# A change to a kernel

A Trainium2 kernel in Tile for eight cores. Each change is traced through the code before it is run; then its result is given, and at the end why.

## The inputs

From the reference program:

~~~python
kernel_name = 'mk_adj_preln_d1_adj_r2_890202'
_drawn_inputs = setup_float32
def setup_float32(seed: int=0):
    np.random.seed(seed)
    _w = jnp.asarray
    def _rec_inputs():
        import jax
        import jax.numpy as jnp
        _gk = jax.random.key(0)
        x = -0.0005207 + 1.001 * jax.random.normal(jax.random.fold_in(_gk, 1), (8192, 128), jnp.float32)
        _a = jax.random.bernoulli(jax.random.fold_in(_gk, 2), 0.000976562, (8192, 8192))
        _a = jnp.logical_or(_a, jnp.swapaxes(_a, -1, -2))
        _a = jnp.logical_or(_a, jnp.eye(8192, dtype=bool))
        _af = _a.astype(jnp.float32)
        _af = _af * jax.random.uniform(jax.random.fold_in(_gk, 3), (8192, 8192), jnp.float32, 0.05, 1)
        adj = _af
        return (x, adj)
    x, adj = _rec_inputs()
    def _L0_gnn_setup():
        import jax, jax.numpy as jnp
        import numpy as np
        N = 8192
        IN_DIM = 128
        OUT_DIM = 128
        def _message(X, A, W):
            deg = jnp.sum(A, axis=1, keepdims=True)
            A_norm = A / jnp.where(deg > 0, deg, 1.0)
            return A_norm @ X @ W
        key = jax.random.key(0)
        k1, k2, k3, k4 = jax.random.split(key, 4)
        X = jax.random.normal(k1, (N, IN_DIM), dtype=jnp.float32)
        A = jax.random.uniform(k2, (N, N), dtype=jnp.float32)
        W_in = jax.random.normal(k3, (IN_DIM, OUT_DIM), dtype=jnp.float32) / np.sqrt(IN_DIM)
        W_out = jax.random.normal(k4, (IN_DIM, OUT_DIM), dtype=jnp.float32) / np.sqrt(IN_DIM)
        return {'X': X, 'A': A, 'W_in': W_in, 'W_out': W_out}
    _L0_gnn_all = _L0_gnn_setup()
    _L0_gnn_in = {k: v for k, v in _L0_gnn_all.items() if k in ('W_in', 'W_out')}
    del _L0_gnn_all
    return {'x': x, 'adj': adj, 'L0_gnn_W_in': _L0_gnn_in['W_in'], 'L0_gnn_W_out': _L0_gnn_in['W_out']}
def setup_float32(seed=0):
    import zlib
    import numpy as np
    out = dict(_drawn_inputs(seed))
    spreads = {}
    factors = {}
    for name, (base, spread) in spreads.items():
        noise = np.random.default_rng([zlib.crc32(name.encode()), seed]).standard_normal(out[name].shape)
        drawn = base * np.exp(spread * noise) if base else spread * noise
        out[name] = jnp.asarray(drawn.astype(out[name].dtype))
    for name, factor in factors.items():
        out[name] = (out[name] * factor).astype(out[name].dtype)
    return out
def setup_inputs():
    return {k: jnp.asarray(v).astype(jnp.bfloat16) for k, v in setup_float32(0).items()}
~~~

## The kernel

This version passes the check below.

~~~python
import concourse.bass as bass
import concourse.tile as tile
from concourse import mybir
from concourse.masks import make_identity
from concourse.replica_groups import get_cc_xor_peer_info
from contextlib import ExitStack
FP32 = mybir.dt.float32
BF16 = mybir.dt.bfloat16
U32 = mybir.dt.uint32
ALU = mybir.AluOpType
ACTF = mybir.ActivationFunctionType
GROUPS = [list(range(8))]
EPS = 1e-5
W = 130
RING = 6
def input_shard_spec():
    return {}
def kernel(tc, ins, outs):
    nc = tc.nc
    x, adj = ins["x"], ins["adj"]
    w_in, w_out = ins["L0_gnn_W_in"], ins["L0_gnn_W_out"]
    out = outs[0]
    with ExitStack() as es:
        const = es.enter_context(tc.tile_pool(name="const", bufs=1))
        lpool = es.enter_context(tc.tile_pool(name="lpool", bufs=RING))
        tpool = es.enter_context(tc.tile_pool(name="tpool", bufs=2))
        spool = es.enter_context(tc.tile_pool(name="spool", bufs=3))
        zpool = es.enter_context(tc.tile_pool(name="zpool", bufs=2))
        ps = es.enter_context(
            tc.tile_pool(name="ps", bufs=1, space=bass.MemoryType.PSUM)
        )
        pid = nc.sync.partition_id()
        xs = const.tile([128, 4, 256], BF16, name="xs")
        xv = x[:, :].rearrange("(g k c q s) d -> c k g q (s d)", g=4, k=4, c=8, s=2)
        def load_x(eng, core, k):
            return eng.dma_start(
                out=xs[:, k, :],
                in_=xv[bass.ds(core, 1), k, :, :, :].rearrange("o g q e -> (o g) q e"),
            )
        wi = const.tile([128, 128], BF16, name="wi")
        wo = const.tile([128, 128], BF16, name="wo")
        epst = const.tile([128, 1], FP32, name="epst")
        nc.gpsimd.memset(epst[:], EPS)
        warm = const.tile([128, 1], FP32, name="warm")
        load_x(nc.sync, pid, 0)
        nc.scalar.activation(warm[:], epst[:], ACTF.Sqrt)
        av = adj[:, :].rearrange(
            "(a t c r s) (g k j) -> c t k g r s a j", a=4, t=4, c=8, s=2, g=4, k=4
        )
        lt = {}
        def load(kp, t2, behind=None):
            t = lpool.tile([128, 2, 4, 512], BF16, name="lt")
            lt[kp, t2] = t
            for g in range(4):
                last = nc.sync.dma_start(
                    out=t[32 * g : 32 * g + 32, :, :, :],
                    in_=av[bass.ds(pid, 1), t2, kp, g, :, :, :, :].rearrange(
                        "o r s a j -> (o r) s a j"
                    ),
                )
                if behind is not None:
                    follow(last, behind, "the first exchange goes ahead of the loads")
                    behind = None
        gran = [(kp, t2) for kp in range(4) for t2 in range(4)]
        load(*gran[0])
        load_x(nc.sync, pid, 1)
        load(*gran[1])
        idle = const.tile([128, 512], BF16, name="idle")
        nc.vector.memset(idle[:], 0.0)
        def keep_warm(n):
            pw = ps.tile([128, 512], FP32, name="z3")
            for _ in range(n):
                nc.tensor.matmul(
                    pw[:], lhsT=idle[:, 0:128], rhs=idle[:], start=True, stop=True
                )
        keep_warm(10)
        ident = const.tile([128, 128], BF16, name="ident")
        make_identity(nc, ident[:])
        sel = const.tile([128, 2, 4, 32], BF16, name="sel")
        for a in range(2):
            rows = slice(64 * a, 64 * a + 64)
            nc.gpsimd.tensor_copy(
                sel[rows, :, :, :],
                ident[rows, rows]
                .rearrange("p (j r) -> p j r", j=2)[:, :, None, :]
                .to_broadcast([64, 2, 4, 32]),
            )
        nc.gpsimd.dma_start(out=wi[:], in_=w_in[:, :])
        gall = const.tile([128, 4, 8, 2 * W], BF16, name="gall")
        zrecv = [const.tile([128, 8, 256], BF16, name=f"zrecv{k}") for k in range(4)]
        oall = const.tile([128, 4, 8, 256], BF16, name="oall")
        cs012 = const.tile([128, 8, 3, 2], FP32, name="cs012")
        cs3 = const.tile([128, 8, 2, 2], FP32, name="cs3")
        crecv012 = const.tile([128, 8, 3, 2], FP32, name="crecv012")
        crecv3 = const.tile([128, 8, 2, 2], FP32, name="crecv3")
        cc = es.enter_context(
            tc.collective(
                replica_groups=GROUPS,
                shared_outs=[gall[:], *[z[:] for z in zrecv], oall[:], crecv012[:], crecv3[:]],
                sems=14,
            )
        )
        st = const.tile([128, 8, 6], FP32, name="st")
        mv = const.tile([128, 8, 2], FP32, name="mv")
        rstd = const.tile([128, 8], FP32, name="rstd")
        hh = spool.tile([128, 2, 8, 128], BF16, name="scr")
        hn, hT = hh[:, 0, :, :], hh[:, 1, :, :]
        h4 = const.tile([128, 4, 8, 128], BF16, name="h4")
        gmine = const.tile([128, 4, 2, W], BF16, name="gmine")
        nc.gpsimd.memset(gmine[:, :, :, 128:130], 1.0)
        def stats(kp):
            for t in (2 * kp, 2 * kp + 1):
                d0 = 128 * (t % 2)
                nc.vector.bn_stats(st[:, t, :], xs[:, kp, d0 : d0 + 128])
            for t in (2 * kp, 2 * kp + 1):
                nc.vector.bn_aggr(mv[:, t, :], st[:, t, :])
        def root(t0, t1):
            return nc.scalar.activation(
                rstd[:, t0:t1], mv[:, t0:t1, 1], ACTF.Sqrt, bias=epst[:]
            )
        def recip(t0, t1):
            return nc.vector.reciprocal(rstd[:, t0:t1], rstd[:, t0:t1])
        def scale(kp, eng):
            for t in (2 * kp, 2 * kp + 1):
                d0 = 128 * (t % 2)
                last = eng.tensor_scalar(
                    hn[:, t, :],
                    xs[:, kp, d0 : d0 + 128],
                    mv[:, t, 0:1],
                    rstd[:, t : t + 1],
                    op0=ALU.subtract,
                    op1=ALU.mult,
                )
            return last
        pts, phs, pgs = {}, {}, {}
        def turn(kps, bank):
            pts[kps] = ps.tile([128, 2 * len(kps), 128], BF16, name=bank)
            for n, kp in enumerate(kps):
                for s in range(2):
                    nc.tensor.transpose(
                        pts[kps][:, 2 * n + s, :], hn[:, 2 * kp + s, :], ident[:]
                    )
        def spread(kp, banks):
            for half in range(2):
                phs[kp, half] = ps.tile([128, 2, 256], FP32, name=banks[half])
            for j in range(2):
                for half in range(2):
                    rows = slice(64 * half, 64 * half + 64)
                    nc.tensor.matmul(
                        phs[kp, half][:, j, :],
                        lhsT=sel[rows, j, :, :].rearrange("p g r -> p (g r)"),
                        rhs=hn[rows, 2 * kp : 2 * kp + 2, :].rearrange(
                            "p t d -> p (t d)"
                        ),
                        start=True,
                        stop=True,
                        tile_position=(64 * half, 0),
                    )
        def keep_columns(kps):
            nc.scalar.activation(
                hT[:, 2 * kps[0] : 2 * kps[-1] + 2, :], pts[kps][:], ACTF.Relu
            )
        def keep_rows(kp, a2, on_dve=False):
            dst = h4[:, 2 * a2 : 2 * a2 + 2, 2 * kp : 2 * kp + 2, :].rearrange(
                "p a t d -> p a (t d)"
            )
            if on_dve:
                nc.vector.tensor_scalar(dst, phs[kp, a2][:], 0.0, None, op0=ALU.max)
            else:
                nc.scalar.activation(dst, phs[kp, a2][:], ACTF.Relu)
        def project(kps, bank):
            pgs[kps] = ps.tile([128, len(kps), 2, 128], FP32, name=bank)
            for n, kp in enumerate(kps):
                for s in range(2):
                    nc.tensor.matmul(
                        pgs[kps][:, n, s, :],
                        lhsT=hT[:, 2 * kp + s, :],
                        rhs=wi[:],
                        start=True,
                        stop=True,
                    )
        def keep_projected(kps):
            nc.scalar.copy(
                gmine[:, kps[0] : kps[-1] + 1, :, 0:128], pgs[kps][:]
            )
        def follow(later, earlier, reason):
            tc.add_manual_dep(
                later.ins,
                earlier.ins.name,
                mybir.DependencyInfo(
                    mybir.DependencyClass.Sync, mybir.DependencyReason.DATA
                ),
                reason=reason,
            )
        def send_g(kp, behind=None):
            inc = cc.remote_dma_broadcast_einops(
                gall[:, kp, :, :],
                gmine[:, kp, :, :].rearrange("p s w -> p (s w)"),
                remote_sem=cc.sems[kp],
                repeat="R p f -> S p R f",
            )
            if behind is not None:
                follow(cc.last_trigger, behind, "the first loads go ahead of the exchange")
            cc.wait_inc(cc.sems[kp], inc, acquire=[gall[:, kp, :, :]])
        zb = {}
        tt = {}
        zs = {}
        yb = [None] * 3
        junk_a = const.tile([128, 1024], BF16, name="junk_a")
        junk_v = [const.tile([128, 512], BF16, name=f"junk_v{i}") for i in range(2)]
        xo = const.tile([128, 8, 128], FP32, name="xo")
        slot_of = {0: (2, 0), 1: (2, 1), 2: (0, 0), 3: (0, 1), 4: (1, 0), 5: (1, 1), 6: (0, 2), 7: (1, 2)}
        def y_of(i):
            bank, slot = slot_of[i]
            return yb[bank][:, slot, :]
        def do_z(kp, t2, ss=(0, 1)):
            if t2 == 0 and ss[0] == 0:
                zb[kp] = [ps.tile([128, 512], FP32, name=f"z{g}") for g in range(4)]
                zs[kp] = zpool.tile([128, 8, 256], BF16, name="zs")
            for s in ss:
                for a in range(4):
                    for g in range(4):
                        nc.tensor.matmul(
                            zb[kp][g][:],
                            lhsT=h4[32 * g : 32 * g + 32, a, 2 * t2 + s, :],
                            rhs=lt[kp, t2][32 * g : 32 * g + 32, s, a, :],
                            start=(t2 == 0 and s == 0 and a == 0),
                            stop=(t2 == 3 and s == 1 and a == 3),
                            tile_position=(32 * g, 0),
                        )
        def evac_z(kp):
            for g in range(4):
                dst = zs[kp][:, :, 64 * g : 64 * g + 64]
                src = zb[kp][g][:].rearrange("p (c j) -> p c j", c=8)
                if kp == 3 and g % 2 == 0:
                    nc.vector.tensor_copy(dst, src)
                else:
                    nc.scalar.copy(dst, src)
        def do_t(kp, t2):
            if t2 == 0:
                tt[kp] = tpool.tile([128, 8, 1024, 2], BF16, name="tt")
            src = (
                lt[kp, t2][:]
                .rearrange("p s a j -> p (s a j)")
                .bitcast(U32)
                .rearrange("p (a b c) -> p b a c", a=8, b=8)
            )
            dst = (
                tt[kp][:]
                .rearrange("p b i s -> p (b i s)")
                .bitcast(U32)
                .rearrange("p (b t a r) -> p t b a r", b=8, t=4, a=8)
            )
            for b in range(0, 8, 4):
                done = nc.vector.transpose(dst[:, t2, b : b + 4, :, :], src[:, b : b + 4, :, :])
            return done
        halved = {}
        def sum_at(kp, b, s, h):
            return cs012[:, b, kp, s : s + 1] if kp < 3 else cs3[:, b, s, h : h + 1]
        def rows_of(kp, h):
            return (0, 1024) if kp < 3 else (512 * h, 512 * h + 512)
        def halve(kp, bs, h=0):
            i0, i1 = rows_of(kp, h)
            half = (i1 - i0) // 2
            for b in bs:
                f = spool.tile([128, 512, 2], FP32, name="scr")
                nc.gpsimd.tensor_tensor(
                    f[:, 0:half, :],
                    tt[kp][:, b, i0 : i0 + half, :],
                    tt[kp][:, b, i0 + half : i1, :],
                    op=ALU.add,
                )
                halved[kp, b, h] = f[:, 0:half, :]
        def sum_on_act(kp, bs, h=0):
            i0, i1 = rows_of(kp, h)
            for b in bs:
                src = halved.get((kp, b, h), tt[kp][:, b, i0:i1, :])
                n = src.shape[1]
                for s in range(2):
                    junk = junk_a[:, n * (s % (1024 // n)) :][:, 0:n]
                    if (kp, b, h) in halved:
                        junk = src[:, :, s]
                    nc.scalar.activation(
                        junk,
                        src[:, :, s],
                        ACTF.Copy,
                        accum_out=sum_at(kp, b, s, h),
                    )
        def sum_on_dve(kp, bs, h=0):
            i0, i1 = rows_of(kp, h)
            half = (i1 - i0) // 2
            for b in bs:
                for s in range(2):
                    nc.vector.scalar_tensor_tensor(
                        junk_v[s][:, 0:half],
                        tt[kp][:, b, i0 : i0 + half, s],
                        1.0,
                        tt[kp][:, b, i0 + half : i1, s],
                        op0=ALU.mult,
                        op1=ALU.add,
                        accum_out=sum_at(kp, b, s, h),
                    )
        def send_z(kp):
            inc = cc.remote_dma_broadcast_einops(
                zrecv[kp][:],
                zs[kp][:],
                remote_sem=cc.sems[4 + kp],
                rearrange="R p S f -> S p R f",
            )
            cc.wait_inc(cc.sems[4 + kp], inc, acquire=[zrecv[kp][:]])
        def send_c(last):
            dst, src = (crecv3, cs3) if last else (crecv012, cs012)
            dst = dst[:].rearrange("p c k s -> p c (k s)")
            sem = cc.sems[13 if last else 12]
            inc = cc.remote_dma_broadcast_einops(
                dst,
                src[:].rearrange("p c k s -> p c (k s)"),
                remote_sem=sem,
                rearrange="R p S f -> S p R f",
            )
            cc.wait_inc(sem, inc, acquire=[dst])
        def do_y(kp, t2, tiles=(0, 1)):
            if yb[0] is None:
                for i in range(3):
                    yb[i] = ps.tile([128, 3, 129], FP32, name=f"y{i}")
            for b0 in (0, 4):
                for i in [2 * t2 + n for n in tiles]:
                    for b in range(b0, b0 + 4):
                        for s in range(2):
                            nc.tensor.matmul(
                                y_of(i),
                                lhsT=tt[kp][:, b, 128 * i : 128 * i + 128, s],
                                rhs=gall[:, kp, b, s * W : s * W + 129],
                                start=(kp == 0 and b == 0 and s == 0 and slot_of[i][1] == 0),
                                stop=(kp == 3 and b == 7 and s == 1),
                                skip_group_check=True,
                            )
        def guarded_reciprocal(dst, src, low):
            nc.vector.tensor_scalar(low, src, 0.0, None, op0=ALU.is_le)
            nc.vector.scalar_tensor_tensor(
                dst, src, 0.0, low, op0=ALU.max, op1=ALU.add
            )
            nc.vector.reciprocal(dst, dst)
        rc = const.tile([128, 8], FP32, name="rc")
        rr = const.tile([128, 8], FP32, name="rr")
        low = const.tile([128, 8], FP32, name="low")
        cdeg = const.tile([128, 8], FP32, name="cdeg")
        def do_rc(last):
            if last:
                some, src, axis = (
                    slice(6, 8),
                    crecv3[:].rearrange("p c s h -> p s c h"),
                    mybir.AxisListType.XY,
                )
                dst = cdeg[:, some]
            else:
                some, src, axis = (
                    slice(0, 6),
                    crecv012[:].rearrange("p c k s -> p k s c"),
                    mybir.AxisListType.X,
                )
                dst = cdeg[:, some].rearrange("p (k s) -> p k s", k=3)
            nc.vector.tensor_reduce(dst, src, axis=axis, op=ALU.add)
            guarded_reciprocal(rc[:, some], cdeg[:, some], low[:, some])
        zsum = const.tile([128, 3, 256], BF16, name="zsum")
        zpart = const.tile([128, 4, 256], BF16, name="zpart")
        def reduce_z(kp):
            zr = zrecv[kp]
            f4 = spool.tile([128, 4, 256], FP32, name="scr")
            nc.gpsimd.tensor_tensor(
                f4[:], zr[:, 0:4, :], zr[:, 4:8, :], op=ALU.add
            )
            nc.gpsimd.tensor_tensor(
                f4[:, 0:2, :], f4[:, 0:2, :], f4[:, 2:4, :], op=ALU.add
            )
            nc.gpsimd.tensor_tensor(
                zsum[:, kp, :], f4[:, 0, :], f4[:, 1, :], op=ALU.add
            )
        def reduce_last():
            zr = zrecv[3]
            nc.gpsimd.tensor_tensor(
                zpart[:], zr[:, 0:4, :], zr[:, 4:8, :], op=ALU.add
            )
        def do_xo(kp):
            if kp % 2 == 0:
                pzs[kp // 2] = ps.tile([128, 4, 128], FP32, name="m")
            pz = pzs[kp // 2]
            parts = [zpart[:, c, :] for c in range(4)]
            if kp < 3:
                parts = [zsum[:, kp, :]]
            for s in range(2):
                for c, part in enumerate(parts):
                    nc.tensor.matmul(
                        pz[:, 2 * (kp % 2) + s, :],
                        lhsT=part.rearrange("p (m s) -> p s m", s=2)[:, s, :],
                        rhs=wo[:],
                        start=(c == 0),
                        stop=(c == len(parts) - 1),
                    )
        pzs = {}
        def keep_xo(kp):
            for s in range(2):
                nc.vector.scalar_tensor_tensor(
                    xo[:, 2 * kp + s, :],
                    pzs[kp // 2][:, 2 * (kp % 2) + s, :],
                    rc[:, 2 * kp + s : 2 * kp + s + 1],
                    xs[:, kp, 128 * s : 128 * s + 128],
                    op0=ALU.mult,
                    op1=ALU.add,
                )
        ov = out[:, :].rearrange("(g k c q s) d -> k g q c (s d)", g=4, k=4, c=8, s=2)
        def finish_tiles(kp, tiles=(0, 1)):
            if len(tiles) == 2:
                two = slice(2 * kp, 2 * kp + 2)
                bank, slot = slot_of[2 * kp]
                guarded_reciprocal(
                    rr[:, two], yb[bank][:, slot : slot + 2, 128], low[:, two]
                )
            for s in tiles:
                i = 2 * kp + s
                if len(tiles) == 1:
                    guarded_reciprocal(
                        rr[:, i : i + 1], y_of(i)[:, 128:129], low[:, i : i + 1]
                    )
                nc.vector.scalar_tensor_tensor(
                    oall[:, kp, 0, 128 * s : 128 * s + 128],
                    y_of(i)[:, 0:128],
                    rr[:, i : i + 1],
                    xo[:, i, :],
                    op0=ALU.mult,
                    op1=ALU.add,
                )
        def finish(kp):
            for arm in tc.SwitchCoreId([mybir.EngineType.Pool], n=512):
                rank = arm.logical % 8
                if rank == 0:
                    arrivals = 0
                    for r in range(1, 8):
                        to = get_cc_xor_peer_info(
                            arm.logical + r, r, node_id_4=arm.node_id_4
                        )
                        arrivals += bin(to.peer_dma_mask).count("1")
                    cc.wait_inc(
                        cc.sems[8 + kp], arrivals, acquire=[oall[:, kp, 1:8, :]]
                    )
                else:
                    to = get_cc_xor_peer_info(
                        arm.logical, rank, node_id_4=arm.node_id_4
                    )
                    cc.remote_dma(
                        oall[:, kp, rank, :],
                        oall[:, kp, 0, :],
                        remote_sem=cc.sems[8 + kp],
                        pid=to.peer_pid,
                        routing_id=to.peer_routing_id,
                        dma_engine_mask=to.peer_dma_mask,
                    )
        def write_out():
            with tc.If(pid == 0):
                for kp in range(4):
                    for g in range(4):
                        nc.sync.dma_start(
                            out=ov[kp, g, :, :, :],
                            in_=oall[32 * g : 32 * g + 32, kp, :, :],
                        )
        es.enter_context(
            tc.manual_schedule(
                engines={
                    mybir.EngineType.PE,
                    mybir.EngineType.DVE,
                    mybir.EngineType.Activation,
                    mybir.EngineType.Pool,
                }
            )
        )
        def step_sums(kp, projected=None):
            halve(kp, (5,))
            evac_z(kp)
            if projected:
                keep_projected(projected)
            send_z(kp)
            halve(kp, (6, 7))
            if kp == 2:
                reduce_z(1)
            sum_on_dve(kp, (0, 1, 2))
            sum_on_act(kp, (3, 5, 4, 6, 7))
            if kp == 2:
                send_c(False)
            if kp != 1:
                reduce_z(kp)
        stats(0)
        root(0, 2)
        recip(0, 2)
        scale(0, nc.vector)
        spread(0, ("y0", "m"))
        keep_rows(0, 0)
        keep_rows(0, 1, True)
        turn((0,), "y1")
        keep_columns((0,))
        keep_warm(3)
        project((0,), "y2")
        keep_projected((0,))
        stats(1)
        root(2, 4)
        send_g(0, recip(2, 4))
        first = scale(1, nc.vector)
        load_x(nc.sync, pid, 2)
        load_x(nc.sync, pid, 3)
        for n in range(2, 16):
            load(*gran[n], behind=first if n == 2 else None)
        nc.gpsimd.dma_start(out=wo[:], in_=w_out[:, :])
        do_t(0, 0)
        do_z(0, 0)
        spread(1, ("y0", "m"))
        turn((1,), "y1")
        keep_rows(1, 0)
        keep_rows(1, 1)
        keep_columns((1,))
        stats(2)
        stats(3)
        root(4, 8)
        recip(4, 8)
        scale(2, nc.vector)
        scale(3, nc.vector)
        do_t(0, 1)
        do_z(0, 1)
        project((1,), "y1")
        keep_projected((1,))
        do_y(0, 0, (0,))
        spread(2, ("y0", "m"))
        keep_rows(2, 0)
        keep_rows(2, 1)
        do_y(0, 0, (1,))
        turn((2, 3), "y1")
        keep_columns((2, 3))
        do_y(0, 1)
        spread(3, ("y1", "m"))
        keep_rows(3, 0)
        keep_rows(3, 1)
        send_g(1, do_t(0, 2))
        do_t(0, 3)
        do_z(0, 2)
        do_z(0, 3)
        project((2, 3), "m")
        do_y(0, 2, (0,))
        do_y(0, 2, (1,))
        do_y(0, 3)
        step_sums(0, (2, 3))
        send_g(2, do_t(1, 0))
        do_t(1, 1)
        do_z(1, 0)
        do_z(1, 1)
        do_t(1, 2)
        do_z(1, 2)
        do_y(1, 0)
        send_g(3, do_t(1, 3))
        do_z(1, 3)
        step_sums(1)
        do_y(1, 1)
        do_y(1, 2)
        do_y(1, 3)
        do_t(2, 0)
        do_t(2, 1)
        do_z(2, 0)
        do_z(2, 1)
        do_t(2, 2)
        do_z(2, 2)
        do_y(2, 0)
        do_t(2, 3)
        do_z(2, 3)
        step_sums(2)
        do_y(2, 1)
        do_y(2, 2)
        do_t(3, 0)
        do_t(3, 1)
        do_z(3, 0)
        do_z(3, 1)
        do_t(3, 2)
        do_z(3, 2)
        sum_on_dve(3, (0, 1))
        sum_on_act(3, (2, 3, 4, 5, 6, 7))
        do_t(3, 3)
        do_z(3, 3)
        evac_z(3)
        send_z(3)
        do_y(2, 3, (0,))
        do_xo(0)
        do_xo(1)
        do_rc(False)
        keep_xo(0)
        keep_xo(1)
        do_y(3, 0)
        finish_tiles(0)
        finish(0)
        sum_on_act(3, (4, 5, 6, 7), 1)
        sum_on_dve(3, (0, 1, 2, 3), 1)
        do_y(3, 1)
        do_xo(2)
        finish_tiles(1)
        finish(1)
        send_c(True)
        reduce_last()
        do_y(3, 2)
        keep_xo(2)
        finish_tiles(2)
        finish(2)
        do_y(3, 3, (0,))
        do_y(2, 3, (1,))
        do_xo(3)
        do_rc(True)
        keep_xo(3)
        finish_tiles(3, (0,))
        do_y(3, 3, (1,))
        finish_tiles(3, (1,))
        finish(3)
        write_out()
~~~

## The check

Each version is built for the chip and then run in the instruction-level simulator with its race detector on. The run must end, and the outputs must be finite and agree with the reference within bounds. A version can fail by a data race, a semaphore race, a deadlock, NaN or inf, wrong values, a read of memory that it has not written, or a refusal by the build. The simulator fills memory that was never written with NaN and refuses most reads of bytes that still belong to an earlier tile. Tile gives a tile its slot at its first write; tiles of one tag take their slots in the order in which the code first writes them, while other ready work may be reordered; a deadlock over slots is found when the kernel is built.

## Change 1, to the kernel above

~~~diff
--- before.py
+++ after.py
@@ -89,9 +89,9 @@
         gall = const.tile([128, 4, 8, 2 * W], BF16, name="gall")
         zrecv = [const.tile([128, 8, 256], BF16, name=f"zrecv{k}") for k in range(4)]
         oall = const.tile([128, 4, 8, 256], BF16, name="oall")
-        cs012 = const.tile([128, 8, 3, 2], FP32, name="cs012")
+        cs012 = const.tile([128, 8, 4, 2], FP32, name="cs012")
         cs3 = const.tile([128, 8, 2, 2], FP32, name="cs3")
-        crecv012 = const.tile([128, 8, 3, 2], FP32, name="crecv012")
+        crecv012 = const.tile([128, 8, 4, 2], FP32, name="crecv012")
         crecv3 = const.tile([128, 8, 2, 2], FP32, name="crecv3")
         cc = es.enter_context(
             tc.collective(
@@ -256,9 +256,9 @@
             return done
         halved = {}
         def sum_at(kp, b, s, h):
-            return cs012[:, b, kp, s : s + 1] if kp < 3 else cs3[:, b, s, h : h + 1]
+            return cs012[:, b, kp + h, s : s + 1] if kp < 3 else cs3[:, b, h, s : s + 1]
         def rows_of(kp, h):
-            return (0, 1024) if kp < 3 else (512 * h, 512 * h + 512)
+            return (0, 1024) if kp < 2 else (512 * h, 512 * h + 512)
         def halve(kp, bs, h=0):
             i0, i1 = rows_of(kp, h)
             half = (i1 - i0) // 2
@@ -346,21 +346,22 @@
         low = const.tile([128, 8], FP32, name="low")
         cdeg = const.tile([128, 8], FP32, name="cdeg")
         def do_rc(last):
-            if last:
-                some, src, axis = (
-                    slice(6, 8),
-                    crecv3[:].rearrange("p c s h -> p s c h"),
-                    mybir.AxisListType.XY,
-                )
-                dst = cdeg[:, some]
-            else:
-                some, src, axis = (
-                    slice(0, 6),
-                    crecv012[:].rearrange("p c k s -> p k s c"),
-                    mybir.AxisListType.X,
-                )
-                dst = cdeg[:, some].rearrange("p (k s) -> p k s", k=3)
-            nc.vector.tensor_reduce(dst, src, axis=axis, op=ALU.add)
+            halves, k = (crecv3[:], 3) if last else (crecv012[:, :, 2:4, :], 2)
+            nc.vector.tensor_reduce(
+                cdeg[:, 2 * k : 2 * k + 2],
+                halves.rearrange("p c h s -> p s c h"),
+                axis=mybir.AxisListType.XY,
+                op=ALU.add,
+            )
+            some = slice(6, 8)
+            if not last:
+                some = slice(0, 6)
+                nc.vector.tensor_reduce(
+                    cdeg[:, 0:4].rearrange("p (k s) -> p k s", k=2),
+                    crecv012[:, :, 0:2, :].rearrange("p c k s -> p k s c"),
+                    axis=mybir.AxisListType.X,
+                    op=ALU.add,
+                )
             guarded_reciprocal(rc[:, some], cdeg[:, some], low[:, some])
         zsum = const.tile([128, 3, 256], BF16, name="zsum")
         zpart = const.tile([128, 4, 256], BF16, name="zpart")
@@ -477,17 +478,18 @@
             halve(kp, (5,))
             evac_z(kp)
             if projected:
-                keep_projected(projected)
+                keep_columns(projected)
             send_z(kp)
             halve(kp, (6, 7))
-            if kp == 2:
-                reduce_z(1)
             sum_on_dve(kp, (0, 1, 2))
+            if projected:
+                sum_on_act(kp, (3,))
+                keep_projected(projected)
+                sum_on_act(kp, (5, 4, 6, 7))
+                reduce_z(kp)
+                return
             sum_on_act(kp, (3, 5, 4, 6, 7))
-            if kp == 2:
-                send_c(False)
-            if kp != 1:
-                reduce_z(kp)
+            reduce_z(kp)
         stats(0)
         root(0, 2)
         recip(0, 2)
@@ -521,7 +523,7 @@
         root(4, 8)
         recip(4, 8)
         scale(2, nc.vector)
-        scale(3, nc.vector)
+        scale(3, nc.gpsimd)
         do_t(0, 1)
         do_z(0, 1)
         project((1,), "y1")
@@ -531,8 +533,6 @@
         keep_rows(2, 0)
         keep_rows(2, 1)
         do_y(0, 0, (1,))
-        turn((2, 3), "y1")
-        keep_columns((2, 3))
         do_y(0, 1)
         spread(3, ("y1", "m"))
         keep_rows(3, 0)
@@ -541,10 +541,10 @@
         do_t(0, 3)
         do_z(0, 2)
         do_z(0, 3)
+        turn((2, 3), "m")
+        do_y(0, 2)
+        do_y(0, 3)
         project((2, 3), "m")
-        do_y(0, 2, (0,))
-        do_y(0, 2, (1,))
-        do_y(0, 3)
         step_sums(0, (2, 3))
         send_g(2, do_t(1, 0))
         do_t(1, 1)
@@ -563,43 +563,52 @@
         do_t(2, 1)
         do_z(2, 0)
         do_z(2, 1)
+        sum_on_dve(2, (0,))
+        sum_on_act(2, (1, 2, 3, 4, 5, 6, 7))
         do_t(2, 2)
         do_z(2, 2)
         do_y(2, 0)
         do_t(2, 3)
         do_z(2, 3)
-        step_sums(2)
+        evac_z(2)
+        send_z(2)
+        sum_on_dve(2, (0, 1, 2, 3), 1)
+        sum_on_act(2, (4, 5, 6, 7), 1)
+        send_c(False)
+        reduce_z(2)
         do_y(2, 1)
         do_y(2, 2)
         do_t(3, 0)
         do_t(3, 1)
         do_z(3, 0)
         do_z(3, 1)
+        sum_on_dve(3, (0, 1))
+        sum_on_act(3, (4, 5, 6, 7))
         do_t(3, 2)
         do_z(3, 2)
-        sum_on_dve(3, (0, 1))
-        sum_on_act(3, (2, 3, 4, 5, 6, 7))
+        sum_on_dve(3, (2, 3))
+        do_xo(0)
+        do_xo(1)
         do_t(3, 3)
         do_z(3, 3)
+        do_rc(False)
         evac_z(3)
         send_z(3)
         do_y(2, 3, (0,))
-        do_xo(0)
-        do_xo(1)
-        do_rc(False)
+        do_y(3, 0)
         keep_xo(0)
-        keep_xo(1)
-        do_y(3, 0)
+        sum_on_act(3, (4, 5, 6, 7), 1)
+        sum_on_dve(3, (0, 1), 1)
         finish_tiles(0)
         finish(0)
-        sum_on_act(3, (4, 5, 6, 7), 1)
-        sum_on_dve(3, (0, 1, 2, 3), 1)
+        keep_xo(1)
+        sum_on_dve(3, (2, 3), 1)
         do_y(3, 1)
+        reduce_last()
+        send_c(True)
         do_xo(2)
         finish_tiles(1)
         finish(1)
-        send_c(True)
-        reduce_last()
         do_y(3, 2)
         keep_xo(2)
         finish_tiles(2)
~~~

### Trace

1. The diff, hunk by hunk.
 - `cs012` and `crecv012` grow from [128, 8, 3, 2] to [128, 8, 4, 2].
 - `sum_at` indexes `kp + h` in `cs012`, and swaps the half and parity axes of `cs3`. `rows_of` now splits kp = 2 into halves as well.
 - `do_rc` is rewritten: two reductions for the first degrees, one for the last.
 - `step_sums` calls `keep_columns(projected)` where `keep_projected(projected)` stood, and moves `keep_projected` after an ACT sum. `reduce_z(kp)` becomes unconditional.
 - `scale(3, ...)` moves to `nc.gpsimd`.
 - `turn((2, 3), "y1")` and `keep_columns((2, 3))` leave the early section. `turn((2, 3), "m")` appears after `do_z(0, 3)`, and `project((2, 3), "m")` now follows `do_y(0, 3)`.
 - The kp = 2 and kp = 3 tail is reordered: sums by half, `send_c`, `do_xo`, `do_rc`, `keep_xo`, `reduce_last`.

2. Column-sum storage. For kp = 0 and 1, h = 0 gives columns 0 and 1. For kp = 2, h = 0 and 1 give columns 2 and 3.
 - Writers of column 2: `sum_on_dve(2, (0,))` and `sum_on_act(2, (1, ..., 7))`, so all eight b.
 - Writers of column 3: `sum_on_dve(2, (0, 1, 2, 3), 1)` and `sum_on_act(2, (4, 5, 6, 7), 1)`, all eight again.
 - For `cs3`, h = 0 is written by DVE (0, 1), ACT (4–7) and DVE (2, 3). h = 1 is written by ACT (4–7), DVE (0, 1) and DVE (2, 3). Nothing is left unwritten before either `send_c`.

3. Are the half-sums taken over rows already transposed? `dst` splits each b into t = 4 runs of 256 pairs, so t2 = 0 and 1 fill rows 0 to 511. `sum_on_dve(2, (0,))` follows `do_t(2, 1)` and reads 0 to 511. The h = 1 sums follow `do_t(2, 3)` and read 512 to 1023. The same holds for kp = 3, whose h = 1 sums come after `do_t(3, 3)`.

4. `do_rc(False)` with k = 2: `crecv012[:, :, 2:4, :]` rearranged to "p s c h" is [128, 2, 8, 2]; XY reduction gives two values into `cdeg[:, 4:6]`. The second reduction takes [128, 2, 2, 8] to `cdeg[:, 0:4]`. `guarded_reciprocal` then reads 0:6, all written. With `last`, k = 3 fills 6:8 from `crecv3`, laid out c, h, s as `sum_at` now writes it. Shapes and values agree.

5. `scale(3, nc.gpsimd)` reads `xs`, `mv` and `rstd` and writes `hn`, all in SBUF. GpSimd is barred from PSUM, so on that count the operands are legal. `spread(3, ...)` and `turn((2, 3), ...)` read `hn` later under tracked dependencies.

6. The moved projection chain. Code order is now:
 - `turn((2, 3), "m")`: PE writes `pts[(2, 3)]`, a PSUM tile named "m".
 - `do_y(0, 2)`, `do_y(0, 3)`.
 - `project((2, 3), "m")`: PE allocates `pgs[(2, 3)]`, again named "m", and reads `lhsT=hT[:, 2 * kp + s, :]` for indices 4 to 7.
 - `step_sums(0, (2, 3))`: `halve(0, (5,))`, `evac_z(0)`, then `keep_columns((2, 3))`, where ACT writes `hT[:, 4:8, :]` from `pts[(2, 3)][:]`.
 The producer of `hT[:, 4:8]` comes after its consumer.

7. Does any earlier line write `hT[:, 4:8]`? `keep_columns((0,))` writes 0:2 and `keep_columns((1,))` writes 2:4. The removed `keep_columns((2, 3))` was the one for 4:8, and its replacement sits inside `step_sums`. So `project((2, 3))`, taken in the order of the code, would read columns that nothing has written.

8. Which is met first: that read, or the bank? Pool `ps` has `bufs=1`, so tag "m" has one slot. Before `turn`, its holder was `phs[3, 1]`, released once `keep_rows(3, 1)` is done, so `turn` obtains the slot. The first write of `pgs[(2, 3)]` then needs the release of `pts[(2, 3)]`, which depends on all its accessors, `keep_columns((2, 3))` among them.

9. Can `keep_columns((2, 3))` run before `project`? It writes `hT[:, 4:8, :]`, bytes that `project` reads earlier in the code, so the write must follow that read. For the first transpose of the group:
 - the first `project` matmul, writing `pgs[:, 0, 0, :]` and reading `hT[:, 4, :]`, waits for the slot of "m";
 - the slot waits for `keep_columns((2, 3))`, the last reader of `pts[(2, 3)]`;
 - `keep_columns((2, 3))` writes `hT[:, 4:8]` in one activation and waits for all four `project` matmuls to have read 4, 5, 6 and 7.
 This is a closed cycle. PE and ACT are both under `manual_schedule`, and in any case no reordering breaks a data dependency and a slot release at once.

10. Would another engine break it? `halve` tiles of tag "scr" take other slots: `hh` holds one, b = 5 and b = 6 take the remaining two, and b = 7 needs one back. The b = 5 tile is read by ACT after `keep_columns`, and `hh` is held by `project`. These only pile up behind the cycle; none frees "m".

11. The tail, briefly. `do_xo(0)` takes "m" after `pgs`, and `do_xo(2)` needs `keep_xo(0)` and `keep_xo(1)`, both of which precede it. `do_rc(False)` waits on the remote sums whose `send_c(False)` is issued well before. `reduce_last` and `send_c(True)` swap order on Pool, and `send_z(3)` precedes both. No further cycle appears there.

12. Weighing. Two faults come from the same misplacement of `keep_columns((2, 3))`. The unwritten read of `hT[:, 4:8]` would need `project` to run, but its output tile cannot get the single "m" slot until the later activation finishes, and that activation waits for `project`. The cycle is certain on every schedule and lies over slots, which the build detects before anything is simulated. The forecast is a deadlock, with an unwritten read as the fallback reading.

Verdict before the run: it deadlocks (chance of passing: 3 in 100).

### Result

The version deadlocked.

~~~text
concourse.bass_interp.DeadlockException: Deadlock detected!
Tile m_624 (needed by I-625, InstMatmult from kernel.py::175) is waiting for a slot of tag 'm' (without tag= or offset=, a tile's tag is its name) of pool 'ps' (bufs=1); all of that tag's slots are held by m_555.
Tile scr_640 (needed by I-641, InstTensorTensor from kernel.py::267) is waiting for a slot of tag 'scr' (without tag= or offset=, a tile's tag is its name) of pool 'spool' (bufs=3); all of that tag's slots are held by scr_171, scr_629, scr_638.
Tile tt_969 (needed by I-970, InstStreamTranspose from kernel.py::255) is waiting for a slot of tag 'tt' (without tag= or offset=, a tile's tag is its name) of pool 'tpool' (bufs=2); all of that tag's slots are held by tt_298, tt_663.
Tile lt_267 (needed by I-268, InstDMACopy from kernel.py::55) is waiting for a slot of tag 'lt' (without tag= or offset=, a tile's tag is its name) of pool 'lpool' (bufs=6); all of that tag's slots are held by lt_237, lt_242, lt_247, lt_252, lt_257, lt_262.
If the tiles on a line above must be live at the same time, raise bufs= for their tag or give some of them another tag.
Core 0, ins I-269, InstDMACopy from kernel.py::55 deadlocked waiting for instruction I-268, InstDMACopy from kernel.py::55 to start in instruction I-269
Core 0, ins I-270, InstDMACopy from kernel.py::55 deadlocked waiting for instruction I-269, InstDMACopy from kernel.py::55 to start in instruction I-270
~~~

## Trying a fix

Steps 8 and 9 found it: `m_624` is `pgs[(2, 3)]`, wanted by matmul I-625 of `project`, while `m_555` is `pts[(2, 3)]`, still awaiting `keep_columns`. Step 10's pile-up is the `scr_640` line. `project` belongs between `keep_columns` and `keep_projected` inside `step_sums`, preserving the change's late projection.

~~~diff
--- before.py
+++ after.py
@@ -480,4 +480,5 @@
             if projected:
                 keep_columns(projected)
+                project(projected, "m")
             send_z(kp)
             halve(kp, (6, 7))
@@ -545,5 +546,4 @@
         do_y(0, 2)
         do_y(0, 3)
-        project((2, 3), "m")
         step_sums(0, (2, 3))
         send_g(2, do_t(1, 0))
~~~

The activation now writes `hT[:, 4:8]` and releases the transposes from "m" before `project` takes that slot, and `keep_projected` follows. The third `halve` tile can then take the slot of `hh` once `project` has read it. PSUM use stays at eight one-bank tags. The remaining risk is a second fault in the reordered tail or in `scale(3, nc.gpsimd)`; recounting the sums and the uses of "m" found none. Chance of passing: 87 in 100.

The patched version passed the check.

The pass confirms that the order `keep_columns`, `project`, `keep_projected` breaks the cycle, and it bears out the reordered tail and `scale(3, nc.gpsimd)` for this check; the patched version was not run on a chip. The patch cures the fault for the check. It gives up only the place of the `project` call at top level, and `do_y(0, 2)` and `do_y(0, 3)` still precede it. Calling `keep_columns((2, 3))` just before `project` there would be another place; no run tested it.

## Why change 1 failed

The deciding rule comes from the code and the message: with `bufs=1`, the last reader of a tile must not depend on the writer of the next tile of its tag. Before the change `keep_columns((2, 3))` stood long before `project((2, 3), "m")`, and `turn` used "y1", so the transposes and the projection did not share a slot.

The read of unwritten `hT[:, 4:8]` has its own rule: a producer must precede its consumer in code order. A second bank for the transposes alone would have left that read in place.

On a chip. The build stops while the instructions are being ordered, so no program exists and nothing reaches a chip.

The trace in hindsight. The forecast of the trace was right. Steps 6 to 9 decided it: consumer before producer, the single "m" slot, then the closed cycle. Step 10 also foretold that the `halve` tiles would pile up behind it.

Step 9 labels its list "For the first transpose of the group", but the bullets begin with the first `project` matmul.

The unwritten read of steps 7 and 12 was never reached, because the build stopped first. The patched version does not have it, since `keep_columns(projected)` precedes `project(projected, "m")` there. It keeps the storage of the sums, `do_rc`, the Pool `scale` and the tail as changed, so its pass bears out steps 2 to 5 and 11 for this check.

To carry over. When a copy out of a tile is moved later, check that it still precedes, in code order, the reader of its output, and that nothing it waits for needs the slot that the copy would release.
